# A change to a kernel

A Trainium2 kernel in raw Bass. Each change is traced through the code before it is run; then its result is given, and at the end why.

## The inputs

The reference program's inputs, by name, type and shape:

~~~text
L0_attn_q_x: float32 [8, 512, 256]
L0_attn_ln1_w: float32 [256]
L0_attn_ln1_b: float32 [256]
L0_attn_wq: float32 [256, 256]
L0_attn_bq: float32 [256]
L0_attn_wk: float32 [256, 256]
L0_attn_bk: float32 [256]
L0_attn_wv: float32 [256, 256]
L0_attn_bv: float32 [256]
L0_attn_wo: float32 [256, 256]
L0_attn_bo: float32 [256]
L0_attn_ln2_w: float32 [256]
L0_attn_ln2_b: float32 [256]
L0_attn_fc_w: float32 [256, 1024]
L0_attn_fc_b: float32 [1024]
L0_attn_proj_w: float32 [1024, 256]
L0_attn_proj_b: float32 [256]
L0_ffn_w_switch: float32 [256, 8]
L0_ffn_b_switch: float32 [8]
L0_ffn_w1: float32 [8, 256, 1024]
L0_ffn_b1: float32 [8, 1024]
L0_ffn_w2: float32 [8, 1024, 256]
L0_ffn_b2: float32 [8, 256]
~~~

## The kernel

This version passes the check below. Parts that the changes do not touch are left out, as marked.

~~~python
from collections import namedtuple
from contextlib import ExitStack
import concourse.bass as bass
from concourse import mybir
F32 = mybir.dt.float32
F32R = mybir.dt.float32r
BF16 = mybir.dt.bfloat16
I32 = mybir.dt.int32
ALU = mybir.AluOpType
ACT = mybir.ActivationFunctionType
AX = mybir.AxisListType.X
P = 128
GROUP = 4
# ... lines 14 to 23 stand in the diff
    T = B * N
    NT = T // P
    NG = NT // GROUP
    KD = D // P
    HEADS = 16
    HD = D // HEADS
    HID = fc_w.shape[1]
    KM = HID // P
    E = b_switch.shape[0]
    CAP = int(CAP_FACTOR * T / E)
    SLOTS = E * CAP
    ST = CAP // P
    EH = w1.shape[2]
    KE = EH // P
    PAIRS = KE // 2
    GT = GROUP * P
    NOWHERE = 1 << 16
    SETS = P // 8
    BATCH = 4 * GROUP
    BATCHES = NT // BATCH
    assert KD == 2 and HEADS * HD == D and KE % 2 == 0 and ST == 2
    x_rows = x_in.rearrange("b n d -> (b n) d")
    out_rows = out.rearrange("b n d -> (b n) d")
    table = nc.dram_tensor("table", [SLOTS, 2], F32).ap()
# ... lines 48 to 50 left out
    with ExitStack() as ctx:
        def sem(name):
            return ctx.enter_context(nc.semaphore(name))
        def sems(name, n):
            return [sem(f"{name}{i}") for i in range(n)]
        def tile(stack, name, shape, dt=F32):
            return stack.enter_context(nc.sbuf_tensor(name, shape, dt))
        def tiles(stack, name, n, shape, dt=F32):
            return [tile(stack, f"{name}{i}", shape, dt) for i in range(n)]
        def f32(ap):
            return ap.bitcast(F32)
# ... lines 62 to 72 left out
        col_rows = E * KE + KM + 4 * KD
        cols = tile(ctx, "cols", [P, col_rows])
        C_FCB = E * KE
# ... lines 76 to 102 left out
        s_mean, s_centred = sem("switch_mean"), sem("switch_centred")
        s_ast, s_art = sem("a_stats"), sem("a_roots")
        s_aturn, s_axt = sem("a_turned"), sem("a_xt_made")
        s_alog, s_alge, s_alt = sem("a_logits"), sem("a_logits_out"), sem("a_logits_turned")
        s_apick, s_aseen, s_acount = sem("a_picked"), sem("a_seen"), sem("a_counted")
        s_aexp, s_adisp, s_amark = sem("a_exped"), sem("a_dispatched"), sem("a_marked")
        s_parts = sem("a_parts")
        s_aslot = sem("a_slotted")
        s_atab, s_apass, s_amade, s_astored = (
            sem("a_slots_made"), sem("a_pass_factors"), sem("a_passed"), sem("a_stored"))
        s_piece = sems("piece_loaded", 4)
        s_shift, s_shifted = sem("last_row_spread"), sem("qkv_rows_shifted")
        s_whigh = sem("middle_high_made")
        s_wlow = sem("middle_low_made")
        s_bstat, s_broot, s_bturn, s_bfeat = sem("b_stats"), sem("b_roots"), sem("b_turned"), sem("b_features")
        s_blog, s_blge, s_blt = sem("b_logits"), sem("b_logits_out"), sem("b_logits_turned")
        s_bpick, s_bexp, s_bseen, s_bcount = sem("b_picked"), sem("b_exped"), sem("b_seen"), sem("b_counted")
        s_bdisp, s_bident, s_bfac, s_bmade = sem("b_dispatched"), sem("b_numbered"), sem("b_factors"), sem("b_passed")
# ... lines 121 to 127 stand in the diff
        def weight_buffers(stack, name):
            raw = tile(stack, f"{name}_raw", [P, KD, EH])
            w2s = tiles(stack, f"{name}_w2", 2, [P, KE, D])
            w1s = [tiles(stack, f"{name}_w1{b}", 2, [P, KD, EH], F32R) for b in range(2)]
            return raw, w1s, w2s
# ... lines 133 to 138 stand in the diff
            else:
                table = None
                slot = tile(stack, f"{n}_slot", [P, E * ST, 1], I32)[:]
                scale = tile(stack, f"{n}_scale", [P, E * ST, 1])[:]
            buf = ExpertBufs(
                table=table, slot=slot, scale=scale,
                token=tile(stack, f"{n}_token", [P, E * ST], I32),
                rows=tiles(stack, f"{n}_rows", 3, [P, ST, D]),
                unit=tiles(stack, f"{n}_unit", 2, [P, ST, D]),
                stat=tiles(stack, f"{n}_stat", 2, [P, ST, 6]),
                mean_var=tiles(stack, f"{n}_mv", 2, [P, ST, 2]),
# ... lines 150 to 157 stand in the diff
            xa = experts(phase, "a", 0, None, x_rows, mid_rows)
            small_a = tile(phase, "ra_small", [P, 9, NT])
            mv_a = tile(phase, "ra_mv", [P, NT, 2])
            fold_q = tile(phase, "fold_q", [P, 3, KD, 3])
            bias_q = tile(phase, "bias_q", [3, D])
            bias_q_parts = tiles(phase, "bias_q_part", 2, [3, D], F32R)
            rstd_a = tile(phase, "ra_rstd", [P, NT])
            with ExitStack() as inner:
                piece_raw = tiles(inner, "piece_raw", 2, [P, KM * D])
            xt_a = [rows[:, s].rearrange("p (k t) -> p k t", k=KD) for rows in xa.buf.rows + xa.buf.unit[0:1]
                    for s in range(ST)]
            lgt_a = tiles(phase, "ra_lgt", 2, [P, P])
            stat_a = tile(phase, "ra_stat", [P, NT, 6])
            lg_a = tile(phase, "ra_lg", [P, NT, E])
            lgb_a = tile(phase, "ra_lgb", [P, NT, E])
            sub_a = tile(phase, "ra_sub", [P, NT, E])
            mask_a = tile(phase, "ra_mask", [P, NT, E])
            hot_a = tile(phase, "ra_hot", [P, NT, E], BF16)
# ... lines 176 to 181 left out
            mark_a = tiles(phase, "ra_mark", MARKS, [P, CAP], BF16)
# ... lines 183 to 188 left out
            place_i = tile(phase, "ra_place_i", [P, CAP], I32)
            place = tile(phase, "ra_place", [P, CAP], BF16)
# ... lines 191 to 234 left out
        with ExitStack() as phase:
            xb = experts(phase, "b", 1, table, late_rows, out_rows)
# ... lines 237 to 259 left out
        def group_at(s, first):
            g, t = divmod(s - first, GROUP)
# ... lines 262 to 267 left out
        def turned_at(s, half):
            found = []
            for n in range((NG - 1) * GROUP):
                g, i = divmod(n, GROUP)
# ... lines 272 to 275 left out
        def passed_at(s):
            g, half = divmod(s - 20, GROUP)
# ... lines 278 to 282 left out
        def issue_keys(engine, n, t):
            i, rows = n % 2, slice(n * P, (n + 1) * P)
            engine.dma_start(keys[i][t * HEADS:(t + 1) * HEADS, :, t * HD:(t + 1) * HD],
                             qkv_rows[1, rows, :].rearrange(
                                 "(s t) (h d) -> t h s d", t=8, h=HEADS)[t]).then_inc(s_kvin[i], 16)
        def issue_queries(engine, n, t):
            i, rows = n % 2, slice(n * P, (n + 1) * P)
            engine.dma_start(queries[i][t * HD:(t + 1) * HD, :, t * HEADS:(t + 1) * HEADS],
                             qkv_rows[0, rows, :].rearrange(
# ... lines 292 to 304 left out
        def ln_column(i, k):
            return cols[:, C_LN + i * KD + k:C_LN + i * KD + k + 1]
        FOLD = 4
        SHIFTED = 3 * KD
        last_row = small_a[:, 0:4].rearrange("p a t -> p (a t)")
        shift_of = [bank[6][:, 0:D], bank[6][:, D:2 * D], bank[7][:, 0:D]]
        def chunks_through(i):
            return sum(c[0] <= i for c in chunks)
        def piece_view(i):
            _, n, parts = pieces[i]
            return piece_raw[i % 2][:, 0:n * (parts[-1][1] + parts[-1][2])].rearrange("p (k n) -> p k n", k=n)
        def piece_cut(i, w, k, c, given):
            cut = w[:, k, c:c + D]
            if i == 0 and c == 0:
                return cut.rearrange("p (h d) -> p d h", h=HEADS) if given else cut.rearrange("p (d h) -> p d h", d=HD)
            return cut
        block = ctx.enter_context(nc.Block())
        @block.sync
        def _(sp):
# ... lines 324 to 330 stand in the diff
                    sp.wait_ge(ex.sem.down, (x - 2) * PAIRS + c + 1)
                sp.dma_start(ex.w2s[x % 2][:, 2 * c:2 * c + 2],
                             w2[x - ex.first, a:b].rearrange("(k p) n -> p k n", p=P)).then_inc(ex.sem.got2[c], 16)
            def store_passed(n):
                sp.wait_ge(s_bmade, n + 2)
                sp.dma_start(out_rows[n * P:(n + 2) * P, :].rearrange("(t p) d -> p t d", p=P),
                             pass_b[:, n % GROUP:n % GROUP + 2]).then_inc(s_bstored[n // 2 % 2], 16)
            def store_in_place(n):
                g, first = n // GROUP, n % (2 * GROUP)
                sp.wait_ge(s_bplace[g % 2], n % GROUP + 2)
                sp.dma_start(out_rows[n * P:(n + 2) * P, :].rearrange("(t p) d -> p t d", p=P),
                             x2[:, first:first + 2]).then_inc(s_bstored[n // 2 % 2], 16)
            def load_x(g):
                sp.dma_start(x_all[:, g * GROUP:(g + 1) * GROUP],
                             x_rows[g * GT:(g + 1) * GT, :].rearrange("(t p) d -> p t d", p=P)).then_inc(
                    s_x[GROUP + g - 1], 16)
            def store_quad(g):
                sp.wait_ge(s_amade, (g + 1) * GROUP)
                sp.dma_start(mid_rows[g * GT:(g + 1) * GT, :].rearrange("(t p) d -> p t d", p=P),
                             x_all[:, g * GROUP:(g + 1) * GROUP]).then_inc(s_astored, 16)
            for n in range(GROUP):
                sp.dma_start(x_all[:, n:n + 1],
                             x_rows[n * P:(n + 1) * P, :].rearrange("(t p) d -> p t d", p=P)).then_inc(s_x[n], 16)
# ... lines 354 to 358 left out
            sp.dma_start(table.rearrange("(p c) r -> p c r", p=P), blank[:]).then_inc(s_blank, 16)
            col_parts = [(b1.rearrange("e (m p) -> (e m) p", p=P), E * KE),
# ... lines 361 to 381 left out
            def read_table(ex):
                sp.dma_start(ex.buf.table[:], ex.slots.rearrange("(c p) r -> p c r", p=P)).then_inc(ex.sem.table, 16)
# ... lines 384 to 391 left out
            for u in range(E * PAIRS):
                x, j = divmod(u, PAIRS)
# ... lines 394 to 413 left out
            def store_grids(n):
                i, rows = n % 2, slice(n * P, (n + 1) * P)
                sp.wait_ge(s_feat, n + 1)
                sp.wait_ge(s_val, n + 1)
                sp.dma_start(qkv_rows[:, rows, :].rearrange("c p d -> p c d"),
                             feats[i][:].rearrange("p (c d) -> p c d", c=3)).then_inc(s_grid[i], 16)
            def load_keys(n):
                i, rows = n % 2, slice(n * P, (n + 1) * P)
# ... lines 422 to 426 left out
                sp.dma_start(values[i][:, :, 0:HD], qkv_rows[2, rows, :].rearrange(
# ... lines 428 to 442 left out
            sp.wait_ge(xa.sem.down, E * PAIRS)
# ... lines 444 to 476 left out
            for u in range((E - 2) * PAIRS):
                x, j = divmod(u, PAIRS)
# ... lines 479 to 482 left out
        def _(pool):
# ... lines 484 to 498 left out
            pool.iota(place_i[:], pattern=[[1, CAP]], base=1, channel_multiplier=0).then_inc(s_pool_const, 1)
# ... lines 500 to 518 left out
            def send(n):
                g, i = divmod(n, GROUP)
# ... lines 521 to 523 left out
                pool.indirect_dma_start(
                    table, bass.IndirectOffsetOnAxis(ap=dest_b[g % 2][:, i:i + 1], axis=0),
                    entry_b[g % 2][:, i], None, bounds_check=SLOTS - 1, oob_is_err=False).then_inc(s_bsent[g % 2], 16)
            def load_rows(x, ex):
                buf, token = ex.buf.rows[x % 3], ex.buf.token
                if x >= ex.first + 3:
                    pool.wait_ge(ex.sem.fin, (x - 2) * ST)
                for s in range(ST):
                    c = (x - ex.first) * ST + s
                    if c == 0:
                        pool.wait_ge(ex.sem.token, ex.end // E)
                    pool.indirect_dma_start(
                        buf[:, s], None, ex.source,
                        bass.IndirectOffsetOnAxis(ap=token[:, c:c + 1], axis=0)).then_inc(ex.sem.rows[x % 3][s], 16)
            def root_rows(x, ex):
                mv, rs = ex.buf.mean_var[x % 2], ex.buf.rstd[x % 2]
                pool.wait_ge(ex.sem.stat, 2 * ST * (x + 1))
                if x >= ex.first + 2:
                    pool.wait_ge(ex.sem.unit, ST * (x - 1))
# ... lines 543 to 545 left out
            def send_rows(x, ex):
                if x == 0:
                    pool.wait_ge(s_astored, 16 * NG)
                for s in range(ST):
                    c = x * ST + s
                    pool.wait_ge(ex.sem.fin, c + 1)
                    pool.indirect_dma_start(
                        ex.target, bass.IndirectOffsetOnAxis(ap=ex.buf.slot[:, c - ex.first * ST], axis=0),
                        ex.buf.fin[c % 4][:], None, bounds_check=T - 1,
                        oob_is_err=False).then_inc(ex.sem.sent[c % 4], 16)
            def run_experts(ex, between=None):
# ... lines 557 to 560 left out
                for u in range(ex.first * PAIRS, ex.end * PAIRS + 2):
                    x, j = divmod(u, PAIRS)
                    if j == 0 and x + 1 < ex.end:
                        root_rows(x + 1, ex)
                    if u >= ex.first * PAIRS + 2:
                        px, pj = divmod(u - 2, PAIRS)
                        if pj == PAIRS - 1:
                            send_rows(px, ex)
                            if px + 3 < ex.end:
# ... lines 570 to 578 left out
            def pass_factors(b):
                these = slice(b * BATCH, (b + 1) * BATCH)
# ... lines 581 to 608 left out
            def root(st, stat, rs, n):
                pool.wait_ge(stat, 2 * (n + 1))
# ... lines 611 to 613 left out
            def low_hidden(g, m):
                u = g * KM + m
                pool.wait_ge(s_hid, 2 * (u + 1))
                if u >= 3:
                    pool.wait_ge(s_down, u - 2)
                pool.tensor_tensor(hids[1][u % 3][:], hid[u % 2][:], f32(hids[0][u % 3][:]),
                                   ALU.subtract).then_inc(s_hidl, 1)
            for i in range(4):
                pool.wait_ge(xa.sem.sent[i], 16 * (E * ST // 4))
            pool.wait_ge(xa.sem.down, E * PAIRS)
            pool.wait_ge(s_wlow, len(chunks))
            pool.wait_ge(s_folded, 2)
            for s in range(MID_STEPS):
                g_up, j_up = divmod(s - 10, GROUP)
                if 0 <= g_up < NG:
                    low_hidden(g_up, 2 * j_up)
# ... lines 630 to 647 left out
                if 0 <= g_up < NG:
                    low_hidden(g_up, 2 * j_up + 1)
# ... lines 650 to 668 left out
        def _(act):
            def features(n, src):
# ... lines 671 to 673 left out
                act.copy(feat[n % GROUP][:], src[:, 0:D].rearrange("p (k t) -> p k t", k=KD)).then_inc(s_bfeat, 1)
            def logits_out_b(g, src):
                act.wait_ge(s_blog, g + 1)
                if g >= 1:
                    act.wait_ge(s_blt, g)
                act.copy(lgt_b[:], src[:, 0:P]).then_inc(s_blge, 1)
            def soften(g):
                act.wait_ge(s_bpick, 7 * g + 4)
                if g >= 2:
                    act.wait_ge(s_bdisp, 9 * (g - 2) + 2)
                act.activation(ex_b[g % 2][:], sub_b[g % 2][:], ACT.Exp).then_inc(s_bexp, 1)
            def identify(g):
                if g >= 2:
                    act.wait_ge(s_bsent[g % 2], 64 * (g // 2))
                act.copy(entry_b[g % 2][:, :, 0].bitcast(I32), token_id[:, g * GROUP:(g + 1) * GROUP]).then_inc(s_bident, 1)
            def high_weights(x, ex, c):
                cut = (slice(None), slice(None), slice(c * 2 * P, (c + 1) * 2 * P))
                act.wait_ge(ex.sem.got1[c], 16 * (x + 1))
# ... lines 692 to 697 stand in the diff
                if x >= ex.first + 2:
                    act.wait_ge(ex.sem.up, (x - 1) * PAIRS)
                act.copy(ex.buf.xts[x % 2][0][:], src).then_inc(ex.sem.xt, 1)
            def relus(x, j, ex):
                u = x * PAIRS + j
                dst = bank[u % 2]
                for i in range(2):
                    m = (x - ex.first) * KE + 2 * j + i
                    bias = cols[:, m:m + 1]
                    if i == 0:
                        act.wait_ge(ex.sem.up, u + 1)
                    if i == 0 and u >= ex.first * PAIRS + 4:
# ... lines 710 to 715 stand in the diff
                    x, j = divmod(u, PAIRS)
                    if x < ex.end:
                        relus(x, j, ex)
                        if j == 2 and x + 1 < ex.end:
                            turn_rows(x + 1, ex)
                    if x + 1 < ex.end:
                        high_weights(x + 1, ex, j)
                    if x < ex.end and between:
                        between(u)
            def turned_rows(n):
                act.wait_ge(s_aturn, n + 1)
                if n >= 8:
                    act.wait_ge(s_alog, n // GROUP - 1)
                act.copy(xt_a[n % 8], bank[n % 3][:, 0:D].rearrange("p (k t) -> p k t", k=KD)).then_inc(s_axt, 1)
            def logits_out(g):
                act.wait_ge(s_alog, g + 1)
                if g >= 2:
                    act.wait_ge(s_alt, g - 1)
                act.copy(lgt_a[g % 2][:], bank[4][:, 0:P]).then_inc(s_alge, 1)
            def soften_a(b):
                these = slice(b * BATCH, (b + 1) * BATCH)
                act.wait_ge(s_apick, 7 * b + 4)
                act.activation(ex_a[:, these], sub_a[:, these], ACT.Exp).then_inc(s_aexp, 1)
            def pass_rows(g):
                for n in range(g * GROUP, (g + 1) * GROUP):
                    if n % BATCH == 0:
                        act.wait_ge(s_apass, 4 * (n // BATCH + 1))
                    act.activation(x_all[:, n], x_all[:, n], ACT.Identity, bias=small_a[:, 7, n:n + 1],
                                   scale=small_a[:, 8, n:n + 1]).then_inc(s_amade, 1)
# ... lines 745 to 757 left out
            act.copy(cols[:], bank[2][:, 0:col_rows]).then_inc(s_cols, 1)
# ... lines 759 to 762 left out
            def middle_weights(u):
                if LATE <= u < LATE + len(chunks):
# ... lines 765 to 770 left out
                    if i in LN_OF:
                        act.activation(high, given, ACT.Identity, scale=ln_column(LN_OF[i], k)).then_inc(s_whigh, 1)
                    else:
                        act.copy(high, given).then_inc(s_whigh, 1)
            run_experts(xa, middle_weights)
            def turn_zn(n):
# ... lines 777 to 779 left out
                act.copy(xnts[0][n % 2][:], bank[B_TURN][:, 0:D].rearrange("p (k t) -> p k t", k=KD)).then_inc(s_xnh, 1)
            def turn_h(n):
                g, t = divmod(n, GROUP)
# ... lines 783 to 785 left out
                act.copy(hnts[0][g % 2][:, :, t * P:(t + 1) * P],
                         bank[B_TURN][:, 0:D].rearrange("p (k t) -> p k t", k=KD)).then_inc(s_hnh, 1)
            def qkv(n):
# ... lines 789 to 792 left out
                act.activation(soft, bank[B_QK][:], ACT.Relu, scale=-1.0).then_inc(s_soft, 1)
                act.wait_ge(s_soft, 2 * n + 1)
                act.activation(soft, soft, ACT.Exp, scale=-1.0).then_inc(s_soft, 1)
                act.wait_ge(s_vv, n + 1)
                act.copy(feats[n % 2][:, 2 * D:3 * D], bank[B_V][:, 0:D]).then_inc(s_val, 1)
# ... lines 798 to 803 left out
            def copy_kvt(n):
# ... lines 805 to 807 left out
                act.copy(kvt[:], bank[B_ATT][:].rearrange("p (i c) -> p i c", i=4)).then_inc(s_kvt, 1)
# ... lines 809 to 824 left out
            for s in range(MID_STEPS):
# ... lines 826 to 829 left out
                g_up, j_up = divmod(s - 10, GROUP)
# ... lines 831 to 836 left out
                if at(s, 5) is not None:
# ... lines 838 to 841 left out
                    act.copy(ots[0][n % 2][:], bank[B_KV][:, 0:D]).then_inc(s_o, 1)
# ... lines 843 to 879 left out
            for n in range(PASSED_IN_STEPS, (NG - 1) * GROUP):
                g, i = divmod(n, GROUP)
# ... lines 882 to 884 left out
                act.activation(row, row, ACT.Identity, bias=fac_b[g % 2][:, 2, i:i + 1],
                               scale=fac_b[g % 2][:, 3, i:i + 1]).then_inc(s_bplace[g % 2], 1)
# ... lines 887 to 895 left out
        def _(dve):
# ... lines 897 to 907 left out
            def choose(g, src):
# ... lines 909 to 920 left out
                dve.tensor_tensor(sub_b[g % 2][:], lg_b[:], best[:, 0].unsqueeze(2).broadcast_to(wide), ALU.subtract).then_inc(s_bpick, 1)
# ... lines 922 to 943 left out
            def dispatch(g):
# ... lines 945 to 952 left out
                dve.tensor_scalar(sm[:, 1], sm[:, 0], float(CAP), float(NOWHERE), ALU.is_gt, ALU.mult).then_inc(s_bdisp, 1)
                dve.scalar_tensor_tensor(out=sm[:, 2], in0=best[:, 1], scalar=float(-CAP), in1=sm[:, 0],
# ... lines 955 to 961 left out
                dve.scalar_tensor_tensor(out=dest[:], in0=sm[:, 2], scalar=float(CAP * E - 1), in1=sm[:, 1],
# ... lines 963 to 974 left out
                dve.wait_ge(s_bfac, 4 * g + 2)
                dve.tensor_scalar(shift, wm, -1.0, None, ALU.mult).then_inc(s_bfac, 1)
            def passed_in_place(n):
                g, i = divmod(n, GROUP)
                dve.wait_ge(s_bfac, 4 * (g + 1))
                dve.wait_ge(s_bturn, n + 1)
                dve.wait_ge(s_x2s[g % 2], 16 * (g // 2 + 1))
                row = x2[:, n % (2 * GROUP)]
                dve.tensor_scalar(row, row, fac_b[g % 2][:, 3, i:i + 1], fac_b[g % 2][:, 2, i:i + 1], ALU.mult,
                                  ALU.add).then_inc(s_bplace[g % 2], 1)
            def passed(n):
                g, i = divmod(n, GROUP)
                if i == 0:
                    dve.wait_ge(s_bfac, 4 * (g + 1))
                if n >= GROUP:
                    dve.wait_ge(s_bstored[n // 2 % 2], 16 * (n // GROUP))
                dve.tensor_scalar(pass_b[:, n % GROUP], x2[:, n % (2 * GROUP)], fac_b[g % 2][:, 3, i:i + 1],
                                  fac_b[g % 2][:, 2, i:i + 1], ALU.mult, ALU.add).then_inc(s_bmade, 1)
# ... lines 993 to 1000 stand in the diff
                for s in range(ST):
                    dve.wait_ge(ex.sem.rows[x % 3][s], 16 * (x // 3 + 1))
                    dve.bn_stats(st[:, s], buf[:, s]).then_inc(ex.sem.stat, 1)
                    if s == 0 and meanwhile:
                        meanwhile(0, PAIRS // 2)
                for s in range(ST):
                    dve.wait_ge(ex.sem.stat, 2 * ST * x + s + 1)
                    dve.bn_aggr(mv[:, s], st[:, s]).then_inc(ex.sem.stat, 1)
                for s in range(ST):
                    if s == 0:
                        dve.wait_ge(ex.sem.root, 2 * (x + 1))
                    if s == 0 and x >= ex.first + 2:
                        dve.wait_ge(ex.sem.turned, x - 1)
                    dve.tensor_scalar(unit[:, s], buf[:, s], mv[:, s, 0:1], rs[:, s:s + 1], ALU.subtract,
                                      ALU.mult).then_inc(ex.sem.unit, 1)
                if meanwhile:
                    meanwhile(PAIRS // 2, PAIRS)
            def low_rows(x, ex):
                hi, lo = ex.buf.xts[x % 2]
                dve.wait_ge(ex.sem.xt, x + 1)
                dve.tensor_tensor(lo[:], bank[4][:].rearrange("p (k c) -> p k c", k=KD), f32(hi[:]),
                                  ALU.subtract).then_inc(ex.sem.xtl, 1)
            def finish(x, ex):
                dst, buf = bank[2 + x % 2], ex.buf.rows[x % 3]
                for s in range(ST):
                    c = x * ST + s
                    if s == 0:
                        dve.wait_ge(ex.sem.down, (x + 1) * PAIRS)
                    if c >= ex.first * ST + 4:
                        dve.wait_ge(ex.sem.sent[c % 4], 16 * (c // 4))
                    dve.scalar_tensor_tensor(out=ex.buf.fin[c % 4][:], in0=dst[:, s * D:(s + 1) * D],
                                             scalar=ex.buf.scale[:, c - ex.first * ST], in1=buf[:, s], op0=ALU.mult,
                                             op1=ALU.add).then_inc(ex.sem.fin, 1)
            def run_experts(ex, between=None, meanwhile=None):
                if ex.slots is None:
                    dve.wait_ge(s_atab, 3)
                else:
                    dve.wait_ge(ex.sem.table, 16)
                dve.tensor_scalar(ex.buf.token[:], ex.buf.slot[:, :, 0], T - 1, None, ALU.min).then_inc(ex.sem.token, 1)
                if ex.slots is None:
                    dve.tensor_reduce(scale_a, found[:, :, 2:PARTS], AX, ALU.add).then_inc(s_atab, 1)
                    middle_biases()
                    dve.wait_ge(s_atab, 4)
                norm_rows(ex.first, ex, meanwhile)
# ... lines 1045 to 1050 stand in the diff
                        if j == 2 and x + 1 < ex.end:
                            low_rows(x + 1, ex)
                    if u >= ex.first * PAIRS + 2:
                        px, pj = divmod(u - 2, PAIRS)
                        if pj == PAIRS - 1:
                            finish(px, ex)
                    if x + 1 < ex.end:
                        low_weights(x + 1, ex, j)
                    if x < ex.end and between:
                        between(u)
            dve.memset(ones_bf[:], 1.0).then_inc(s_dve_const, 1)
            dve.memset(f32(ones_two[:]), 0.0).then_inc(s_dve_const, 1)
            dve.memset(centred[:], 0.0).then_inc(s_centred, 1)
            dve.memset(mean_mat[:], 1.0 / D).then_inc(s_centred, 1)
            dve.memset(seen_a[:, 0], 0.0).then_inc(s_aseen, 1)
            wide = [P, BATCH, E]
            def stats_a(g):
                for n in range(g * GROUP, (g + 1) * GROUP):
                    if g == 0:
# ... lines 1070 to 1076 left out
            def choose_a(b):
                these, step = slice(b * BATCH, (b + 1) * BATCH), 7 * b
# ... lines 1079 to 1091 left out
                dve.tensor_tensor(sub_a[:, these], lgb_a[:, these], best.unsqueeze(2).broadcast_to(wide),
                                  ALU.subtract).then_inc(s_apick, 1)
# ... lines 1094 to 1107 left out
            def factors_a(b):
                these, step = slice(b * BATCH, (b + 1) * BATCH), 11 * b
# ... lines 1110 to 1122 left out
                dve.tensor_tensor(rest_a[:, these], fields_a[:, these, 1], parts_a[:, these, 2],
                                  ALU.subtract).then_inc(s_adisp, 1)
# ... lines 1125 to 1127 left out
                dve.tensor_tensor(parts_a[:, these, 4], rest_a[:, these], parts_a[:, these, 3],
                                  ALU.subtract).then_inc(s_adisp, 1)
# ... lines 1130 to 1135 left out
            def marks_a(b):
                these, step = slice(b * BATCH, (b + 1) * BATCH), 11 * b
# ... lines 1138 to 1149 left out
            def middle_biases():
# ... lines 1151 to 1156 left out
                dve.tensor_tensor(low[:], bias_raw[:], f32(high[:]), ALU.subtract).then_inc(s_bias_split, 1)
# ... lines 1158 to 1160 left out
                dve.tensor_tensor(low_q, by_dim, f32(high_q), ALU.subtract).then_inc(s_bias_split, 1)
                dve.tensor_copy(bias_q[:], bias_raw[0:3, :]).then_inc(s_bias_split, 1)
            for g in range(NG):
                stats_a(g)
                if g == 0:
                    dve.wait_ge(s_mean, 1)
                    dve.tensor_tensor(centred[:, :, 0:E], switch_w[:], bank[7][:, 0:E].unsqueeze(1).broadcast_to([P, KD, E]),
                                      ALU.subtract).then_inc(s_centred, 1)
# ... lines 1169 to 1176 left out
                    dve.tensor_tensor(parts_a[:, :, 1], fields_a[:, :, 0], parts_a[:, :, 0], ALU.subtract).then_inc(s_parts, 1)
# ... lines 1178 to 1184 left out
            slot_a, scale_a = xa.buf.slot[:, :, 0], xa.buf.scale[:, :, 0]
# ... lines 1186 to 1192 left out
            def middle_weights(u):
                if LATE <= u < LATE + len(chunks):
# ... lines 1195 to 1198 left out
                    if i in LN_OF:
                        dve.scalar_tensor_tensor(out=low, in0=piece_cut(i, view, k, c, True), scalar=ln_column(LN_OF[i], k),
                                                 in1=f32(high), op0=ALU.mult, op1=ALU.subtract).then_inc(s_wlow, 1)
                    else:
                        dve.tensor_tensor(low, piece_cut(i, view, k, c, True), f32(high), ALU.subtract).then_inc(s_wlow, 1)
                if 0 <= u - LATE + 1 < SHIFTED:
# ... lines 1205 to 1207 left out
                    dve.scalar_tensor_tensor(out=row, in0=row, scalar=ln_column(0, k), in1=shift_of[c // D],
                                             op0=ALU.mult, op1=ALU.subtract).then_inc(s_shifted, 1)
# ... lines 1210 to 1217 left out
                if u == FOLD + 2:
# ... lines 1219 to 1226 left out
                    dve.tensor_tensor(low[:], bias_q[:], f32(high[:]), ALU.subtract).then_inc(s_bias_split, 1)
# ... lines 1228 to 1230 left out
                    dve.tensor_tensor(low_q, by_dim, f32(high_q), ALU.subtract).then_inc(s_bias_split, 1)
# ... lines 1232 to 1235 left out
            def low_o(n):
                dve.wait_ge(s_o, n + 1)
                dve.tensor_tensor(ots[1][n % 2][:], bank[B_KV][:, 0:D], f32(ots[0][n % 2][:]), ALU.subtract).then_inc(s_ol, 1)
# ... lines 1239 to 1251 left out
            def low_zn(n):
                dve.wait_ge(s_xnh, n + 1)
                dve.tensor_tensor(xnts[1][n % 2][:], bank[B_TURN][:, 0:D].rearrange("p (k t) -> p k t", k=KD),
                                  f32(xnts[0][n % 2][:]), ALU.subtract).then_inc(s_xnl, 1)
            def low_h(n):
                g, t = divmod(n, GROUP)
                dve.wait_ge(s_hnh, n + 1)
                dve.tensor_tensor(hnts[1][g % 2][:, :, t * P:(t + 1) * P],
                                  bank[B_TURN][:, 0:D].rearrange("p (k t) -> p k t", k=KD),
                                  f32(hnts[0][g % 2][:, :, t * P:(t + 1) * P]), ALU.subtract).then_inc(s_hnl, 1)
            def aggregate(st, stat, n):
                dve.wait_ge(stat, 2 * n + 1)
                dve.bn_aggr(st[:, 6:8], st[:, 0:6]).then_inc(stat, 1)
# ... lines 1265 to 1279 left out
            dve.wait_ge(xa.sem.down, E * PAIRS)
            dve.memset(seen_sum[:, 0], 0.0).then_inc(s_bseen, 1)
            dve.memset(zn[:, D - 1:D], 1.0).then_inc(s_zn, 1)
            for s in range(MID_STEPS):
# ... lines 1284 to 1291 left out
                if n1 is not None:
                    st = stz[n1 % 3]
                    dve.wait_ge(s_rsz, 3 * (n1 + 1))
                    dve.tensor_scalar(z[n1 % 5][:], x1[n1 % 8][:], st[:, 6:7], st[:, 8:9], ALU.subtract,
# ... lines 1296 to 1298 left out
                if n1 is not None:
                    if n1 >= 1:
                        dve.wait_ge(s_znt, n1)
                    dve.tensor_scalar(zn[:, 0:D - 1], x1[n1 % 8][:, 0:D - 1], st[:, 6:7], st[:, 9:10], ALU.subtract,
# ... lines 1303 to 1343 left out
                if n5 is not None:
# ... lines 1345 to 1348 left out
                    dve.tensor_scalar(hn[:], xo[n5 % 3][:], st[:, 6:7], st[:, 8:9], ALU.subtract,
# ... lines 1350 to 1372 left out
        def _(pe):
            def mm(dst, left, right, start=False, stop=False):
                return pe.matmul(dst, left, right, start=start, stop=stop, skip_group_check=True)
            def product(dst, left, right, first, last):
                (lh, ll), (rh, rl) = left, right
                mm(dst, lh, rh, start=first)
                mm(dst, lh, rl)
                return mm(dst, ll, rh, stop=last)
            def add_bias(dst, rows, first):
                mm(dst, ones_two[:, 0:P], rows, start=first)
# ... lines 1383 to 1389 left out
            def logits(g, dst):
                pe.wait_ge(s_bfeat, (g + 1) * GROUP)
                for k in range(KD):
                    for i in range(GROUP):
                        last = mm(dst[32 * i:32 * i + 32, 0:P], centred[:, k], feat[i][:, k], k == 0, k == KD - 1)
# ... lines 1395 to 1398 left out
            def count(g, dst):
# ... lines 1400 to 1402 left out
                mm(dst, upto[:], hot[:], start=True)
                for j in range(GROUP - 1):
                    mm(dst[:, j + 1:], ones_bf[:], hot[:, j:j + 1].broadcast_to([P, GROUP - 1 - j, E]))
                pe.wait_ge(s_bseen, 2 * g + 1)
                mm(dst, ones_bf[:], seen_sum[:, g % 2:g % 2 + 1].broadcast_to([P, GROUP, E]), stop=True).then_inc(s_bcount, 1)
            def turn_rows(x, ex):
                dst, unit = bank[4], ex.buf.unit[x % 2]
                pe.wait_ge(ex.sem.unit, ST * (x + 1))
                if x > ex.first:
                    pe.wait_ge(ex.sem.xtl, x)
                for k in range(KD):
                    for s in range(ST):
                        last = turn(dst[:, k * CAP + s * P:k * CAP + (s + 1) * P], unit[:, s, k * P:(k + 1) * P])
                last.then_inc(ex.sem.turned, 1)
            def up(x, j, ex):
                u = x * PAIRS + j
                dst = bank[u % 2]
                hi, lo = ex.w1s[x % 2]
# ... lines 1421 to 1429 stand in the diff
                        last = product(dst[:, i * CAP:(i + 1) * CAP],
                                       (hi[:, k, m * P:(m + 1) * P], lo[:, k, m * P:(m + 1) * P]),
                                       (xh[:, k], xl[:, k]), k == 0, k == KD - 1)
                last.then_inc(ex.sem.up, 1)
            def down(x, j, ex):
                u = x * PAIRS + j
                dst = bank[2 + x % 2]
                h, w = ex.buf.h[u % 4], ex.w2s[x % 2]
                if j == 0:
                    if x >= ex.first + 2:
                        pe.wait_ge(ex.sem.fin, ST * (x - 1))
                    if x == 0:
                        pe.wait_ge(s_bias_rows, 32)
                        pe.wait_ge(s_pool_const, 12)
# ... lines 1444 to 1455 stand in the diff
                for u in range(ex.first * PAIRS, ex.end * PAIRS + 2):
                    x, j = divmod(u, PAIRS)
                    if x < ex.end:
                        up(x, j, ex)
                        if j == 2 and x + 1 < ex.end:
                            turn_rows(x + 1, ex)
                    if u >= ex.first * PAIRS + 2:
                        px, pj = divmod(u - 2, PAIRS)
                        down(px, pj, ex)
                    if between:
                        between(u)
            def turn_x(n):
                g = n // GROUP
                pe.wait_ge(*((s_x[n], 16) if g == 0 else (s_x[GROUP + g - 1], 16)))
                if n >= 3:
                    pe.wait_ge(s_axt, n - 2)
                for k in range(KD):
                    last = turn(bank[n % 3][:, k * P:(k + 1) * P], x_all[:, n, k * P:(k + 1) * P])
                last.then_inc(s_aturn, 1)
            def logits_a(g):
# ... lines 1476 to 1480 left out
                for k in range(KD):
                    for i in range(GROUP):
                        last = mm(bank[4][32 * i:32 * i + 32, 0:P], centred[:, k], xt_a[(g * GROUP + i) % 8][:, k],
# ... lines 1484 to 1488 left out
            def count_a(b):
# ... lines 1490 to 1494 left out
                mm(dst, upto[:], hot_a[:, b0:b0 + BATCH], start=True)
                for j in range(BATCH - 1):
                    mm(dst[:, j + 1:], ones_bf[:], hot_a[:, b0 + j:b0 + j + 1].broadcast_to([P, BATCH - 1 - j, E]))
                mm(dst, ones_bf[:], seen_a[:, b:b + 1].broadcast_to([P, BATCH, E]), stop=True).then_inc(s_acount, 1)
            def slot_tokens(b):
                sums = bank[7][:, 0:E * ST * PARTS].rearrange("p (e s f) -> p s e f", s=ST, f=PARTS)
                pe.wait_ge(s_adisp, 11 * b + 9)
                for n in range(b * BATCH, (b + 1) * BATCH):
                    pe.wait_ge(s_amark, n + 1)
                    for s in range(ST):
                        last = mm(sums[:, s], mark_a[n % MARKS][:, s * P:(s + 1) * P], left_a[:, n], n == 0 and s == 0,
# ... lines 1506 to 1508 left out
            for g in range(NG + 2):
# ... lines 1510 to 1512 left out
                if g == 0:
# ... lines 1514 to 1516 left out
                    for k in range(KD):
                        last = mm(bank[7][:, 0:E], mean_mat[:], switch_w[:, k], k == 0, k == KD - 1)
# ... lines 1519 to 1531 left out
            def fold_ln1(u):
                if u == FOLD:
# ... lines 1534 to 1537 left out
                    mm(bank[6][:, 0:2 * D], last_row, piece_view(0)[:, KD - 1, 0:2 * D], True, True)
                    mm(bank[7][:, 0:D], last_row, piece_view(0)[:, KD - 1, 2 * D:3 * D], True, True)
                    for i in range(3):
                        for k in range(KD):
                            last = mm(bank[5][0:3, 0:D], fold_q[:, i, k], piece_view(0)[:, k, i * D:(i + 1) * D],
# ... lines 1543 to 1546 left out
            for m in range(KM):
                for k in range(KD):
                    last = mm(bank[B_DOWN][:, m:m + 1], piece_view(2)[:, k, m * P:(m + 1) * P], ln_column(3, k),
                              m == k == 0, m == KM - 1 and k == KD - 1)
            last.then_inc(s_folded, 1)
            def sum_kv(n):
# ... lines 1553 to 1555 left out
                for i in range(4):
                    for j in range(4):
                        last = mm(bank[B_ATT][32 * j:32 * j + 32, i * P:(i + 1) * P], values[n % 2][:, set_of(i, j)],
# ... lines 1559 to 1565 left out
            def sum_att(n):
                pe.wait_ge(s_kv, n + 1)
                pe.wait_ge(s_qin[n % 2], 16 * 8 * (n // 2 + 1))
                for i in range(4):
                    for j in range(4):
                        last = mm(bank[B_ATT][32 * j:32 * j + 32, i * P:(i + 1) * P], kv[:, i, 32 * j:32 * j + 32],
# ... lines 1572 to 1578 left out
            def up_mid(g, m):
# ... lines 1580 to 1590 left out
                for k in range(KD):
                    last = product(bank[b][:], (up_w[0][:, k, m * P:(m + 1) * P], up_w[1][:, k, m * P:(m + 1) * P]),
                                   (hnts[0][g % 2][:, k], hnts[1][g % 2][:, k]), k == 0, k == KD - 1)
                last.then_inc(s_up, 1)
            def down_mid(g, m):
# ... lines 1596 to 1598 left out
                for t in range(GROUP):
# ... lines 1600 to 1604 left out
                    last = product(dst, (hids[0][u % 3][:, t * P:(t + 1) * P], hids[1][u % 3][:, t * P:(t + 1) * P]),
                                   (down_w[0][:, m], down_w[1][:, m]), False, m == KM - 1)
                last.then_inc(s_down, 1)
            def project(n):
# ... lines 1609 to 1611 left out
                for k in range(KD):
                    last = product(dst, (ots[0][n % 2][:, k * P:(k + 1) * P], ots[1][n % 2][:, k * P:(k + 1) * P]),
                                   (o_w[0][:, k], o_w[1][:, k]), False, k == KD - 1)
                last.then_inc(s_wo, 1)
            def qkv(n, v_free):
                hi, lo = xnts[0][n % 2], xnts[1][n % 2]
                pe.wait_ge(s_xnl, n + 1)
                for b, c0, w, done in ((B_QK, 0, 2 * D, s_qk), (B_V, 2 * D, D, s_vv)):
# ... lines 1620 to 1624 left out
                    for k in range(KD):
                        last = product(dst, (hi[:, k], lo[:, k]),
# ... lines 1627 to 1635 left out
            for s in range(MID_STEPS):
                g_up, j_up = divmod(s - 10, GROUP)
                g_down, j_down = divmod(s - 11, GROUP)
# ... lines 1639 to 1751 left out
~~~

## The check

Each version is built for the chip and then run in the instruction-level simulator with its race detector on. The run must end, and the outputs must be finite and agree with the reference within bounds. A version can fail by a data race, a semaphore race, a deadlock, NaN or inf, wrong values, a read of memory that it has not written, or a refusal by the build. The simulator fills memory that was never written with NaN and refuses most reads of bytes that still belong to an earlier tile.

## Change 1, to the kernel above

~~~diff
--- before.py
+++ after.py
@@ -14,10 +14,10 @@
 EPS = 1e-5
 ATTN_EPS = 1e-6
 CAP_FACTOR = 0.5
-ExpertBufs = namedtuple("ExpertBufs", "table slot token scale rows unit stat mean_var rstd xts h fin")
+ExpertBufs = namedtuple("ExpertBufs", "table slot token scale rows unit stat mean_var rstd xts h fin hs")
 ExpertSems = namedtuple("ExpertSems", "table token rows stat root unit turned xt xtl up relu down fin sent "
-                                      "got1 got2 high1 low1")
-Experts = namedtuple("Experts", "slots source target first end raw w1s w2s buf sem")
+                                      "got1 got2 high1 low1 hlow")
+Experts = namedtuple("Experts", "slots source target first end raw w1s w2s buf sem split w2p")
 def build(nc, x_in, ln1_w, ln1_b, wq, bq, wk, bk, wv, bv, wo, bo, ln2_w, ln2_b,
           fc_w, fc_b, proj_w, proj_b, w_switch, b_switch, w1, b1, w2, b2, out):
     B, N, D = x_in.shape
@@ -121,7 +121,7 @@
         s_bsent, s_bstored = sems("b_sent", 2), sems("b_stored", 2)
         s_bplace = sems("b_passed_in_place", 2)
         one = {f: sem(f"experts_{f}") for f in ("table", "token", "stat", "root", "unit", "turned", "xt", "xtl",
-                                                "up", "relu", "down", "fin", "high1", "low1")}
+                                                "up", "relu", "down", "fin", "high1", "low1", "hlow")}
         expert_sems = ExpertSems(
             rows=[sems(f"experts_rows{b}", ST) for b in range(3)], sent=sems("experts_sent", 4),
             got1=sems("experts_got1", PAIRS), got2=sems("experts_got2", PAIRS), **one)
@@ -133,6 +133,9 @@
         def experts(stack, name, second, slots, source, target):
             raw, w1s, w2s = weight_buffers(stack, name)
             n = f"x{name}"
+            split = SPLIT if second else 0
+            w2p = [tiles(stack, f"{name}_w2p{b}", 2, [P, 2 * SPLIT, D], F32R) for b in range(2)] if second else None
+            hs = [tiles(stack, f"{n}_hs{b}", SPLIT, [P, 2, CAP], F32R) for b in range(2)] if second else None
             if second:
                 table = tile(stack, f"{n}_table", [P, E * ST, 2])
                 slot, scale = table[:, :, 0:1].bitcast(I32), table[:, :, 1:2]
@@ -150,8 +153,15 @@
                 rstd=tiles(stack, f"{n}_rstd", 2, [P, ST]),
                 xts=[tiles(stack, f"{n}_xt{b}", 2, [P, KD, CAP], F32R) for b in range(2)],
                 h=tiles(stack, f"{n}_h", 4, [P, 2, CAP]),
-                fin=tiles(stack, f"{n}_fin", 4, [P, D]))
-            return Experts(slots, source, target, second * E, (second + 1) * E, raw, w1s, w2s, buf, expert_sems)
+                fin=tiles(stack, f"{n}_fin", 4, [P, D]), hs=hs)
+            return Experts(slots, source, target, second * E, (second + 1) * E, raw, w1s, w2s, buf, expert_sems, split, w2p)
+        SPLIT = 2
+        def parts_made(x, c, second):
+            return x * PAIRS + max(x - E, 0) * SPLIT + c + (min(c, SPLIT) if x >= E else 0) + 1 + second
+        def relus_made(u, whole):
+            x, j = divmod(u, PAIRS)
+            split = max(x - E, 0) * SPLIT + (min(j + whole, SPLIT) if x >= E else 0)
+            return 2 * (u + 1) + split
         with ExitStack() as phase:
             x_all = tile(phase, "x_all", [P, NT, D])
             tile(phase, "below_values", [P, 2, SETS, 32])
@@ -324,7 +334,7 @@
             def load_weights(x, ex, c):
                 a, b = c * 2 * P, (c + 1) * 2 * P
                 if x > ex.first:
-                    sp.wait_ge(ex.sem.low1, (x - 1) * PAIRS + c + 1)
+                    sp.wait_ge(ex.sem.low1, parts_made(x - 1, c, False))
                 sp.dma_start(ex.raw[:, :, a:b],
                              w1[x - ex.first, :, a:b].rearrange("(k p) n -> p k n", p=P)).then_inc(ex.sem.got1[c], 16)
                 if x >= ex.first + 2:
@@ -692,6 +702,11 @@
                 if x >= ex.first + 2:
                     act.wait_ge(ex.sem.up, (x - 2) * PAIRS + c + 1)
                 act.copy(ex.w1s[x % 2][0][cut], ex.raw[cut]).then_inc(ex.sem.high1, 1)
+                if c < ex.split:
+                    act.wait_ge(ex.sem.got2[c], 16 * (x + 1))
+                    if x >= ex.first + 2:
+                        act.wait_ge(ex.sem.down, (x - 2) * PAIRS + c + 1)
+                    act.copy(ex.w2p[0][x % 2][:, 2 * c:2 * c + 2], ex.w2s[x % 2][:, 2 * c:2 * c + 2]).then_inc(ex.sem.high1, 1)
             def turn_rows(x, ex):
                 src = bank[4][:].rearrange("p (k c) -> p k c", k=KD)
                 act.wait_ge(ex.sem.turned, x + 1)
@@ -710,6 +725,9 @@
                         act.wait_ge(ex.sem.down, u - 3)
                     act.activation(ex.buf.h[u % 4][:, i], dst[:, i * CAP:(i + 1) * CAP], ACT.Relu,
                                    bias=bias).then_inc(ex.sem.relu, 1)
+                if j < ex.split:
+                    act.wait_ge(ex.sem.relu, relus_made(u, False))
+                    act.copy(ex.buf.hs[0][j][:], ex.buf.h[u % 4][:]).then_inc(ex.sem.relu, 1)
             def run_experts(ex, between=None):
                 turn_rows(ex.first, ex)
                 for u in range(ex.first * PAIRS, ex.end * PAIRS + 2):
@@ -993,8 +1011,18 @@
             def low_weights(x, ex, c):
                 high, low = ex.w1s[x % 2]
                 cut = (slice(None), slice(None), slice(c * 2 * P, (c + 1) * 2 * P))
-                dve.wait_ge(ex.sem.high1, x * PAIRS + c + 1)
+                dve.wait_ge(ex.sem.high1, parts_made(x, c, False))
                 dve.tensor_tensor(low[cut], ex.raw[cut], f32(high[cut]), ALU.subtract).then_inc(ex.sem.low1, 1)
+                if c < ex.split:
+                    pair = slice(2 * c, 2 * c + 2)
+                    dve.wait_ge(ex.sem.high1, parts_made(x, c, True))
+                    dve.tensor_tensor(ex.w2p[1][x % 2][:, pair], ex.w2s[x % 2][:, pair], f32(ex.w2p[0][x % 2][:, pair]),
+                                      ALU.subtract).then_inc(ex.sem.low1, 1)
+            def low_hidden(u, ex):
+                j = u % PAIRS
+                dve.wait_ge(ex.sem.relu, relus_made(u, True))
+                dve.tensor_tensor(ex.buf.hs[1][j][:], ex.buf.h[u % 4][:], f32(ex.buf.hs[0][j][:]),
+                                  ALU.subtract).then_inc(ex.sem.hlow, 1)
             def norm_rows(x, ex, meanwhile=None):
                 buf, unit = ex.buf.rows[x % 3], ex.buf.unit[x % 2]
                 st, mv, rs = ex.buf.stat[x % 2], ex.buf.mean_var[x % 2], ex.buf.rstd[x % 2]
@@ -1045,6 +1073,8 @@
                 low_rows(ex.first, ex)
                 for u in range(ex.first * PAIRS, ex.end * PAIRS + 2):
                     x, j = divmod(u, PAIRS)
+                    if u > ex.first * PAIRS and (u - 1) // PAIRS < ex.end and (u - 1) % PAIRS < ex.split:
+                        low_hidden(u - 1, ex)
                     if x < ex.end:
                         if j == 0 and x + 1 < ex.end:
                             norm_rows(x + 1, ex)
@@ -1421,9 +1451,9 @@
                 xh, xl = ex.buf.xts[x % 2]
                 if j == 0:
                     pe.wait_ge(ex.sem.xtl, x + 1)
-                pe.wait_ge(ex.sem.low1, u + 1)
+                pe.wait_ge(ex.sem.low1, parts_made(x, j, False))
                 if u >= ex.first * PAIRS + 2:
-                    pe.wait_ge(ex.sem.relu, 2 * (u - 1))
+                    pe.wait_ge(ex.sem.relu, relus_made(u - 2, False))
                 for i in range(2):
                     m = 2 * j + i
                     for k in range(KD):
@@ -1444,12 +1474,21 @@
                         pe.wait_ge(s_dve_const, 6)
                     for s in range(ST):
                         add_bias(dst[:, s * D:(s + 1) * D], bias_rows[:, (2 + x - ex.first) * D:(3 + x - ex.first) * D], s == 0)
-                pe.wait_ge(ex.sem.relu, 2 * (u + 1))
-                pe.wait_ge(ex.sem.got2[j], 16 * (x + 1))
+                if j < ex.split:
+                    pe.wait_ge(ex.sem.low1, parts_made(x, j, True))
+                    pe.wait_ge(ex.sem.hlow, (x - ex.first) * ex.split + j + 1)
+                else:
+                    pe.wait_ge(ex.sem.relu, relus_made(u, True))
+                    pe.wait_ge(ex.sem.got2[j], 16 * (x + 1))
                 for i in range(2):
                     m = 2 * j + i
                     for s in range(ST):
-                        last = mm(dst[:, s * D:(s + 1) * D], h[:, i, s * P:(s + 1) * P], w[:, m], stop=m == KE - 1)
+                        out, rows = dst[:, s * D:(s + 1) * D], slice(s * P, (s + 1) * P)
+                        if j < ex.split:
+                            last = product(out, (ex.buf.hs[0][j][:, i, rows], ex.buf.hs[1][j][:, i, rows]),
+                                           (ex.w2p[0][x % 2][:, m], ex.w2p[1][x % 2][:, m]), False, m == KE - 1)
+                        else:
+                            last = mm(out, h[:, i, rows], w[:, m], stop=m == KE - 1)
                 last.then_inc(ex.sem.down, 1)
             def run_experts(ex, between=None):
                 turn_rows(ex.first, ex)
~~~

### Trace

1. Hunks in order.
 - Namedtuples: new fields `hs`, `hlow`, `split`, `w2p`.
 - Semaphores: one new, `experts_hlow`.
 - `experts`: for the second set only, `w2p` (two parts by two buffers, `[P, 4, D]` F32R) and `hs` (two parts by two slots, `[P, 2, CAP]` F32R).
 - `SPLIT = 2`, with count helpers `parts_made` and `relus_made`.
 - SP `load_weights`: the `low1` threshold.
 - ACT `high_weights`: a copy of a w2 pair into `w2p[0]`, incrementing `high1`.
 - ACT `relus`: a copy of `h[u % 4]` into `hs[0][j]`, incrementing `relu`.
 - DVE `low_weights`: a second subtract, incrementing `low1`. New `low_hidden`, incrementing `hlow`.
 - DVE loop: `low_hidden(u - 1, ex)` at the head of trip u.
 - PE `up`: new thresholds for `low1` and `relu`.
 - PE `down`: `product` for j < 2, the old matmul otherwise.

2. Python names. Is `SPLIT` defined before use? It is assigned after `def experts` but before `xa = experts(...)` runs, so the closure finds it. `one` supplies `hlow`, and rows, sent, got1 and got2 supply the rest. `Experts(...)` passes 12 values for 12 fields. In `down`, `out` and `rows` are local names; DRAM `out` is not used in that function. Tile names `b_w2p00` and `xb_hs00` are new among the printed ones. Closed.

3. `parts_made`, taking PAIRS as 4. The code needs `j == 2` to occur or later rows are never turned, and `meanwhile(PAIRS // 2, PAIRS)` treats PAIRS as halves. For x < E the result is x*4+c+1, the old value. At x = E, above a base of 4E, issued increments are c0 first 1, c0 second 2, c1 first 3, c1 second 4, c2 5, c3 6. The formula gives c0 False 1, True 2; c1 False 1+1+1 = 3, True 4; c2 2+2+1 = 5; c3 6. At x = E+1 the added (x-E)*2 + 4 makes base 6, so c0 gives 7. For the last x = 2E-1, c3 gives 6(E-1)+6 = 6E. It matches both `high1` (ACT only in the printed lines) and `low1` (DVE only).

4. `relus_made`. At x = E, relative to 8E: j0 relus 1, 2, copy 3; j1 relus 4, 5, copy 6; j2 7, 8; j3 9, 10. Formula: j0 False 2, True 3; j1 False 4+1 = 5, True 6; j2 either way 6+2 = 8; j3 10. At x = E+1, j0 False gives 10+2 = 12. PE's `up` waits `relus_made(u - 2, False)`: both activations have left bank u%2, and the later copy reads SBUF `h`, not the bank. In phase a it reduces to 2(u-1), the old value. Closed.

5. Does the ACT copy of `h` race with the activations before it on the same engine? `act.wait_ge(ex.sem.relu, relus_made(u, False))` stands between them and is met only when both activations have completed. The next copy or relu writes other tiles. Closed by that wait.

6. Reuse of `hs[0][j]`. With PAIRS 4 the slot was last used at u-4. In `relus`, `act.wait_ge(ex.sem.down, u - 3)` for u >= first*4+4 means downs 0..u-4 are complete. At u = 4E+4 the threshold is 4E+1, so down 4E, which reads slot 0, is finished. That down waited on `hlow`, so DVE's read is finished too. `hs[1][j]` is written after DVE has seen the new copy's `relu` count, which follows the same down wait. `h[u % 4]` is protected in the same way, since the split down no longer reads `h` but waits on `hlow`, whose subtract did. Closed.

7. `hlow` count: DVE makes one per split unit, at trips j = 1 and j = 2. PE waits (x-E)*2+j+1: 1, 2, then 3, 4 at E+1, and 2E at the end. In phase a, split is 0 and neither side runs. At the tail, trip 8E sees u-1 with j = 3, so nothing is missing; the last split unit is handled at j = 2 of the last expert. Closed.

8. `w2s` lifetime. The new readers are the ACT copy and the DVE subtract. ACT waits `got2[c] >= 16*(x+1)`, the full DMA count on a semaphore for that pair; DVE follows ACT's second `high1`. The reload for x+2 waits `down >= x*PAIRS+c+1`; that down waited `parts_made(x, c, True)` on `low1`, which follows both reads. Could two loads for one c be in flight and fill the count early? The load for x+1 first waits `low1` at `parts_made(x, c, False)`. DVE gets there after `high1`'s first part, and the w2 load of x may still be in flight then. For x+1 >= first+2 the w2 load also waits `down` of (x-1, c).

9. Following that question for the new `got2` wait: can loads x and x+1 meet `16*(x+1)` jointly? Take c = 0, x = E+1. Load E+2 of pair 0 needs down (E, 0) and `low1` for (E+1, 0), first part. ACT reaches the `got2` wait for E+1 after that first part, so w2 load E+2 may be issued while load E+1 is unfinished if down (E, 0) is done. Load E+1 had no down wait, being under first+2, and it was issued straight after its raw load. For x = E+2, load x waits on down (E, 0) and load x+1 on down (E+1, 0). Down (E+1, 0) needs `low1` second part of E+1 only.

10. Is the overlap reachable at x = E+2? Down (E+1, 0) runs at PE trip (E+1, 2), after `up(E+1, 1)` and `up(E+1, 2)`. It needs `hlow` of (E+1, 0), issued by DVE at trip (E+1, 1), after DVE's trip (E+1, 0) with `low_weights(E+2, 0)`. That call waits the second `high1`, which follows `got2` for E+2. So load E+2 is complete before down (E+1, 0), and load E+3 cannot be issued earlier. For x = E+1, load E+2 waits down (E, 0), which needs `hlow` from DVE trip (E, 1), after `low_weights(E+1, 0)` at trip (E, 0), which needed `got2` for E+1. For x = E, load E+1 has no down wait, only `low1 >= parts_made(E, c, False)`. ACT may not yet have seen `got2` for E. Both w2 loads of pair c can then be in flight, because `low1`'s first part needs only the raw data. They target different buffers but share `got2[c]`.

11. How real is that overlap? Per load, SP issues raw and then w2 for the same c. The raw load must land, ACT copies, DVE subtracts, SP issues another raw load and then w2. The same pattern existed before for PE's `got2` wait: load E+1 needed `low1` of (E, c) while PE waited `got2[j] >= 16*(E+1)`. The wait semantics are unchanged but now sit earlier on ACT. The w2 transfer issued just after raw needs to outlast two engine operations and a DMA start. It is a narrow possibility; intervening SP waits are partly left out.

12. `w2p` reuse: ACT waits `down >= (x-2)*PAIRS+c+1` before overwriting. For x = E+2, c = 1 that is 4E+2, after down (E, 1). DVE's `w2p[1]` write follows ACT's increment. Index m is at most 3 in a size-4 axis. Closed.

13. Deadlock? At ACT trip (x, c), `got2` for x+1 needs down (x-1, c), made by PE at trip (x-1, c)+2, which needs DVE at trip (x-1, c)+1. All lie earlier. DVE trip (x, 1) waits relu (x, 0), needing PE trip (x, 0) and down u-4; `finish(x-1)` comes after it and waits PE trip (x, 1), whose inputs exist. PE's down of u-2 needs DVE at the head of trip u-1, while `up(u)` of a later expert needs `low1` from the preceding expert's trips. No cycle in the printed order.

14. Operands. ACT and DVE write F32R SBUF tiles, as they already do for `w1s`; each DVE instruction has two full-height SBUF inputs starting in the same quadrant. `product(..., False, last)` writes `bank[2 + x % 2]` in the bias group's region with start False. Values keep high*high, high*low and low*high, dropping only low*low.

15. Space and placement. `w2p` adds 4*4*256*4 = 16 KiB and `hs` 4*2*256*4 = 8 KiB per partition, with CAP 256. The total cannot be formed. The tiles precede the table, rows and later tiles of phase b, so addresses shift against the middle phase's buffers. Lines 191 to 234 and the first `high_weights(E, ...)` calls are left out, so aliasing cannot be judged there.

16. Weighing. Counts, reuse and order close for every printed access. The riskiest new access is the reuse of `hs[0][j]`, closed by `act.wait_ge(ex.sem.down, u - 3)`. What remains is the narrow shared `got2` count at x = E and the shifted addresses; both are possible rather than shown. The forecast is a pass, with a race as the likeliest alternative.

Verdict before the run: it passes the check (chance of passing: 69 in 100).

### Result

The version failed with a semaphore race.

~~~text
SemaphoreRace: SP (I-1024) increments semaphore 203:experts_got20 from 144 to 160 and is not ordered after Activation (I-3859)'s wait for it >= 144, which can be met by SP (I-1011) (incremented it to 144) and also by this update: on hardware the wait may pass after either.
~~~

## Trying a fix

Step 10 found this at x = E = 8. SP (I-1011) loads w2 pair 0 of expert 8 and brings `experts_got20` to 144; SP (I-1024), for expert 9, waits only for the first `low1` part, so Activation (I-3859)'s wait for 144 is unordered with it.

~~~diff
--- before.py
+++ after.py
@@ -335,5 +335,5 @@
                 a, b = c * 2 * P, (c + 1) * 2 * P
                 if x > ex.first:
-                    sp.wait_ge(ex.sem.low1, parts_made(x - 1, c, False))
+                    sp.wait_ge(ex.sem.low1, parts_made(x - 1, c, c < ex.split))
                 sp.dma_start(ex.raw[:, :, a:b],
                              w1[x - ex.first, :, a:b].rearrange("(k p) n -> p k n", p=P)).then_inc(ex.sem.got1[c], 16)
~~~

For a split pair SP now waits for the second `low1`, which DVE makes after the second `high1`, hence after ACT's `got2` wait for the preceding expert. Pair 1 is closed alike; unsplit pairs and phase a keep their counts. That second part needs only loads already issued and older downs, so no cycle appears. The aliasing of the new tiles with left-out middle-phase buffers, and the space total, remain the main risk; a pass is likelier than not. Chance of passing: 73 in 100.

The patched version passed the check.

The run confirms that the added edge closes the race and that no second fault stops the check; it was not run on a chip. The patch cures the fault. It gives up an overlap: the raw w1 reload of a split pair, which needs just the first `low1` part, now also waits for the w2 split, and later experts get that wait although their `down` wait sufficed. A wait before the w2 `dma_start` would leave the raw load free.

## Why change 1 failed

The deciding rule: an increment that a wait did not count, and that could meet it in place of one that it counted, has to be ordered after that wait, or after the increments that it counted. A count of 33 on `low1`, with PAIRS = 4, names the w1 subtract, which shows neither; 34 names the w2 subtract, behind ACT's wait.

Before the change ACT had no wait on `got2`; the printed lines do not show what ordered PE's.

A chip could be harmed: the Trainium skill's DMA page says two DMAs in flight on one semaphore can fill a count before the first has fully landed. ACT could then copy stale w2 bytes.

The trace in hindsight. Steps 10 and 11 reached the fault. Step 10 says "Both w2 loads of pair c can then be in flight" and "share `got2[c]`". Step 11 then discounted it as "a narrow possibility", and step 16 forecast a pass. Step 16's "Counts, reuse and order close for every printed access" was false for this pair. The check looks for missing order, so a narrow window is no defence.

Step 11 also took comfort from PE's older `got2` wait and said "The wait semantics are unchanged". ACT is a new waiter, however, and its wait has to be checked against SP's next load on its own. That the older wait passed the check says nothing of the new one, which stands earlier.

Step 9's worry about x = E+1 was rightly withdrawn in step 10. Its last sentence, that down (E+1, 0) needs only the second `low1` part, was false: that down also waits on `hlow`, and step 10 closed the later experts by that wait. The shifted addresses of step 15 are also in the patched version, so they caused no failure there.

To carry over. When a change adds a waiter on another engine to a DMA semaphore reused by successive loads, check that each later load is ordered after that new wait or after the increments it counts, above all for the first loads that skip the buffer-reuse wait. An unordered pair once found, in which the later increment can meet the wait in place of one that it counts, is the fault, however short its window.
